# A change to a kernel

A Trainium2 kernel in Tile for eight cores. Each change is traced through the code before it is run; then its result is given, and at the end why.

## The inputs

From the reference program:

~~~python
kernel_name = 'mk_adj_preln_d1_adj_r2_7eca2c'
_drawn_inputs = setup_float32
def setup_float32(seed: int=0):
    np.random.seed(seed)
    _w = jnp.asarray
    def _rec_inputs():
        import jax
        import jax.numpy as jnp
        _gk = jax.random.key(0)
        x = -0.0002928 + 1 * jax.random.normal(jax.random.fold_in(_gk, 1), (8, 1024, 256), jnp.float32)
        _a = jax.random.bernoulli(jax.random.fold_in(_gk, 2), 0.00390625, (1024, 1024))
        _af = _a.astype(jnp.float32)
        adj = _af
        return (x, adj)
    x, adj = _rec_inputs()
    def _L0_gnn_setup():
        import jax, jax.numpy as jnp
        import numpy as np
        B, N, D, H = (4, 1024, 256, 8)
        HD = D // H
        key = jax.random.key(0)
        ks = jax.random.split(key, 10)
        x = jax.random.normal(ks[0], (B, N, D), dtype=jnp.float32)
        adj = (jax.random.uniform(ks[1], (N, N)) < 0.1).astype(jnp.float32)
        s = 1.0 / np.sqrt(D)
        Wq = jax.random.normal(ks[2], (D, D), dtype=jnp.float32) * s
        Wk = jax.random.normal(ks[3], (D, D), dtype=jnp.float32) * s
        Wv = jax.random.normal(ks[4], (D, D), dtype=jnp.float32) * s
        Wo = jax.random.normal(ks[5], (D, D), dtype=jnp.float32) * s
        bq = jnp.zeros((D,), jnp.float32)
        bk = jnp.zeros((D,), jnp.float32)
        bv = jnp.zeros((D,), jnp.float32)
        bo = jnp.zeros((D,), jnp.float32)
        return {'x': x, 'adj': adj, 'Wq': Wq, 'bq': bq, 'Wk': Wk, 'bk': bk, 'Wv': Wv, 'bv': bv, 'Wo': Wo, 'bo': bo}
    _L0_gnn_all = _L0_gnn_setup()
    _L0_gnn_in = {k: v for k, v in _L0_gnn_all.items() if k in ('Wq', 'bq', 'Wk', 'bk', 'Wv', 'bv', 'Wo', 'bo')}
    del _L0_gnn_all
    return {'x': x, 'adj': adj, 'L0_gnn_Wq': _L0_gnn_in['Wq'], 'L0_gnn_bq': _L0_gnn_in['bq'], 'L0_gnn_Wk': _L0_gnn_in['Wk'], 'L0_gnn_bk': _L0_gnn_in['bk'], 'L0_gnn_Wv': _L0_gnn_in['Wv'], 'L0_gnn_bv': _L0_gnn_in['bv'], 'L0_gnn_Wo': _L0_gnn_in['Wo'], 'L0_gnn_bo': _L0_gnn_in['bo']}
def setup_float32(seed=0):
    import zlib
    import numpy as np
    out = dict(_drawn_inputs(seed))
    spreads = {'L0_gnn_bq': (0.0, 0.664),
     'L0_gnn_bk': (0.0, 0.8),
     'L0_gnn_bv': (0.0, 0.1),
     'L0_gnn_bo': (0.0, 0.1)}
    factors = {}
    for name, (base, spread) in spreads.items():
        noise = np.random.default_rng([zlib.crc32(name.encode()), seed]).standard_normal(out[name].shape)
        drawn = base * np.exp(spread * noise) if base else spread * noise
        out[name] = jnp.asarray(drawn.astype(out[name].dtype))
    for name, factor in factors.items():
        out[name] = (out[name] * factor).astype(out[name].dtype)
    return out
def setup_inputs():
    return {k: jnp.asarray(v).astype(jnp.bfloat16) for k, v in setup_float32(0).items()}
~~~

## The kernel

This version passes the check below. Parts that the changes do not touch are left out, as marked.

~~~python
import math
import concourse.bass as bass
import concourse.tile as tile
from concourse import mybir
BF = mybir.dt.bfloat16
F32 = mybir.dt.float32
ACT = mybir.ActivationFunctionType
ALU = mybir.AluOpType
AX = mybir.AxisListType
N, D, H, HD = 1024, 256, 8, 32
NT = 8
EPS = 1e-5
SCALE = 1.0 / math.sqrt(HD)
CHUNKS = [(0, 2), (2, 2), (4, 2), (6, 1), (7, 1)]
# ... lines 15 to 20 stand in the diff
def kernel(tc, ins, outs):
    nc = tc.nc
    out = outs[0]
    with tc.sbuf_pool(name="const", bufs=1) as cp:
        oki, kept = fast(tc, ins, out, cp)
# ... lines 26 to 31 stand in the diff
    engines = {
        mybir.EngineType.PE, mybir.EngineType.DVE, mybir.EngineType.Activation, mybir.EngineType.Pool,
    }
    with (
        tc.sbuf_pool(name="work", bufs=2) as wp,
        tc.sbuf_pool(name="escore", bufs=EBUFS) as ep,
        tc.psum_pool(name="psS", bufs=2) as psS,
        tc.psum_pool(name="psX", bufs=2) as psX,
        tc.psum_pool(name="psA", bufs=1) as psA,
        tc.manual_schedule(engines=engines),
    ):
        xs = cp.tile([128, NT, D], BF, name="xs")
        xv = x[0].rearrange("(p t) d -> p t d", t=NT)
        W = {}
        for nm in ("Wq", "Wk", "Wv", "Wo"):
            W[nm] = cp.tile([128, 2, D], BF, name=nm)
        def loadw(eng, nm):
            eng.dma_start(out=W[nm][:], in_=ins["L0_gnn_" + nm].rearrange("(c p) e -> p c e", p=128))
        adjs = cp.tile([128, NT, N], BF, name="adjs")
        av_ = adj.rearrange("(p t) k -> p t k", t=NT)
        bqk = cp.tile([128, 3, 2], BF, name="bqk")
        bo = cp.tile([128, D], BF, name="bo")
        def loadb(eng, j, nm):
            eng.dma_start(out=bqk[:, j, :], in_=ins["L0_gnn_" + nm].rearrange("(c p) -> p c", p=128))
        nc.sync.dma_start(out=xs[:, 0:1, :], in_=xv[:, 0:1, :])
        nc.scalar.dma_start(out=xs[:, 1:2, :], in_=xv[:, 1:2, :])
# ... lines 58 to 60 left out
        nc.sync.dma_start(out=xs[:, 2:4, :], in_=xv[:, 2:4, :])
        loadw(nc.sync, "Wq")
        loadw(nc.sync, "Wk")
        nc.sync.dma_start(out=xs[:, 4:8, :], in_=xv[:, 4:8, :])
# ... lines 65 to 70 left out
        nc.sync.dma_start(out=bo[:], in_=ins["L0_gnn_bo"][:].partition_broadcast(128))
        ident = cp.tile([128, 128], BF, name="ident")
        onesf = cp.tile([128, 128], BF, name="onesf")
        onesn = cp.tile([128, 128], BF, name="onesn")
        nc.gpsimd.memset(onesf[:], 1.0)
        nc.gpsimd.affine_select(
            out=ident[:], in_=onesf[:], pattern=[[-1, 128]], compare_op=ALU.is_equal,
            fill=0.0, base=0, channel_multiplier=1,
        )
        zeros = cp.tile([128, 256], BF, name="zeros")
        nc.vector.memset(zeros[:], 0.0)
        epst = cp.tile([128, 1], F32, name="epst")
        nc.gpsimd.memset(epst[:], EPS)
        expo = cp.tile([128, 4], F32, name="expo")
        nc.gpsimd.memset(expo[:], -0.5)
        bqk32 = cp.tile([128, 3, 2], F32, name="bqk32")
        V = cp.tile([128, NT, H, VW], BF, name="V")
        nc.gpsimd.memset(V[:, :, :, HD : HD + 1], 1.0)
        nc.gpsimd.memset(onesn[:], 1.0 / N)
        hsum = cp.tile([128, 2, 8], BF, name="hsum")
        nc.gpsimd.memset(hsum[:], 0.0)
        for h in range(H):
            r = 32 * (h % 4)
            nc.gpsimd.memset(hsum[r : r + 32, h // 4, h : h + 1], 1.0)
        hT = cp.tile([128, 2, N], BF, name="hT")
        QT = cp.tile([128, 2, N], BF, name="QT")
        KT = cp.tile([128, 2, N], BF, name="KT")
        st = cp.tile([128, NT, 6], F32, name="st")
        mv = cp.tile([128, NT, 2], F32, name="mv")
        rstd = cp.tile([128, NT], F32, name="rstd")
        hn = cp.tile([128, NT, D], BF, name="hn")
        AT = cp.tile([128, NT, N], BF, name="AT")
        lone = cp.tile([128, NT], F32, name="lone")
# ... lines 104 to 125 stand in the diff
                begun.add(0)
                nc.tensor.matmul(
                    spare[0][:, 272:512], lhsT=zeros[:, 0:128], rhs=zeros[:, 0:240],
# ... lines 129 to 217 stand in the diff
        bndb = cp.tile([8, 1], BF, name="bndb")
        okm = cp.tile([1, 1], F32, name="okm")
        okall = cp.tile([1, 8], F32, name="okall")
        okf = cp.tile([1, 1], F32, name="okf")
        oki = cp.tile([1, 1], mybir.dt.int32, name="oki")
        def guard_sq(i, hg, half):
# ... lines 224 to 268 stand in the diff
                    kt = kt0 + kj
                    nc.tensor.matmul(
# ... lines 271 to 291 stand in the diff
            new = (ci, hg) not in accs
            if (ci, hg) in fresh:
                fresh.remove((ci, hg))
                new = True
            elif new:
                accs[ci, hg] = psA.tile([128, 512], F32, name=f"acc{hg}")
            acc = spare[0] = accs[ci, hg]
            for i in (2 * hp + 1, 2 * hp):
                for kj in range(4 // nt):
                    for q in range(nt):
                        o = q * 4 * VW + i * VW
                        nc.tensor.matmul(
                            acc[:, o : o + VW], lhsT=Es[k][:, i, kj, q * 128 : q * 128 + 128],
# ... lines 305 to 503 stand in the diff
    with (
        tc.sbuf_pool(name="fb", bufs=1) as fp,
        tc.sbuf_pool(name="fbw", bufs=1) as fw,
        tc.psum_pool(name="fbS", bufs=1) as fS,
        tc.psum_pool(name="fbX", bufs=1) as fX,
    ):
        mine = fp.tile([128, NT, D], BF, name="fmine")
        Qh = fp.tile([HD, H, N], BF, name="Qh")
        Kh = fp.tile([HD, H, N], BF, name="Kh")
        for h in range(H):
            r = 32 * (h % 4)
            nc.sync.dma_start(out=Qh[:, h, :], in_=QT[r : r + 32, h // 4, :])
            nc.sync.dma_start(out=Kh[:, h, :], in_=KT[r : r + 32, h // 4, :])
        with tc.For_i(0, NT) as t:
            madd = fw.tile([128, NT, 128], F32, name="madd")
            nc.vector.tensor_scalar(
                madd[:], adjs[:, bass.ds(t, 1), :].rearrange("q o (p t) -> q (o t) p", t=NT), 1.0, 1e9,
                ALU.subtract, ALU.mult,
            )
            on = fw.tile([128, D], BF, name="fon")
            for h in range(H):
                S = fS.tile([128, N], F32, name="fS")
                for c in range(2):
                    nc.tensor.matmul(
                        S[:, c * 512 : c * 512 + 512], lhsT=Qh[:, h, bass.ds(t * 128, 128)],
# ... lines 529 to 531 left out
                nc.vector.scalar_tensor_tensor(
                    sm[:], S[:], SCALE, madd[:].rearrange("q t p -> q (t p)"), ALU.mult, ALU.add
# ... lines 534 to 564 left out
        every = fp.tile([128, 8, NT, D], BF, name="fevery")
        with tc.collective(replica_groups=[list(range(8))], shared_outs=[every[:]], sems=1) as cc:
            inc = cc.remote_dma_broadcast_einops(
                every[:], mine[:], remote_sem=cc.sems[0], repeat="R p t d -> S p R t d"
            )
            cc.wait_inc(cc.sems[0], inc, acquire=[every[:]])
        nc.sync.dma_start(out=out.rearrange("r (p t) d -> p r t d", t=NT), in_=every[:])
~~~

## The check

Each version is built for the chip and then run in the instruction-level simulator with its race detector on. The run must end, and the outputs must be finite and agree with the reference within bounds. A version can fail by a data race, a semaphore race, a deadlock, NaN or inf, wrong values, a read of memory that it has not written, or a refusal by the build. The simulator fills memory that was never written with NaN and refuses most reads of bytes that still belong to an earlier tile. Tile gives a tile its slot at its first write; tiles of one tag take their slots in the order in which the code first writes them, while other ready work may be reordered; a deadlock over slots is found when the kernel is built.

## Change 1, to the kernel above

~~~diff
--- before.py
+++ after.py
@@ -15,6 +15,8 @@
 VW = HD + 1
 GROUPS = [(0, 1), (2,), (3,), (4,)]
 EBUFS = 8
+FLAG = 1
+T0 = 6600
 SAFE = 30.0
 def input_shard_spec():
     return {"x": (("core_a", "core_b", "hbm"), None, None)}
@@ -26,6 +28,75 @@
         ok = nc.values_load(oki[:], min_val=0, max_val=1)
         with tc.If(ok == 0):
             fallback(tc, out, *kept)
+class Task:
+    def __init__(self, eng, dur, prio, fn, deps, ring=None, frees=None, fixed=None, flex=False, after=0):
+        self.eng, self.dur, self.prio, self.fn, self.deps = eng, dur, prio, fn, deps
+        self.ring, self.frees, self.fixed, self.flex, self.after = ring, frees, fixed, flex, after
+        self.end = None
+def plan():
+    steps = []
+    for ci, (t0, nt) in enumerate(CHUNKS):
+        kts = range(0, NT, 4 // nt)
+        if ci == 0:
+            steps += [(ci, t0, nt, hg, kt0) for kt0 in kts for hg in range(2)]
+        else:
+            steps += [(ci, t0, nt, hg, kt0) for hg in range(2) for kt0 in kts]
+    ufirst = [2 * next(k for k, s in enumerate(steps) if s[0] == c) for c in range(len(CHUNKS))]
+    return ufirst, 2 * len(steps), steps, None
+def order(tasks):
+    free = {"pe": 400, "act": 2300, "dve": 2200, "pool": 2800, "dma": 0}
+    rings, ring_end, frees_left = [], {}, {}
+    for t in tasks:
+        if t.frees is not None:
+            frees_left[t.frees] = frees_left.get(t.frees, 0) + 1
+    todo, out, last_pe = list(tasks), [], 400
+    def ready(t, eng):
+        r = t.fixed if t.fixed is not None else 0
+        for d in t.deps:
+            if d.end is None:
+                return None
+            same = d.eng == eng
+            r = max(r, d.end + (0 if d.eng == "dma" else 60 if same else 220 if d.eng == "pe" else 160) + t.after)
+        if t.ring is not None and t.ring not in rings and len(rings) >= 2:
+            old = rings[-2]
+            if frees_left[old]:
+                return None
+            r = max(r, ring_end[old] + 160)
+        return r
+    while todo:
+        best = None
+        for t in todo:
+            opts = [(t.eng, t.dur if not isinstance(t.dur, tuple) else t.dur[0])]
+            if isinstance(t.eng, tuple):
+                opts = list(zip(t.eng, t.dur))
+            cand = None
+            for eng, dur in opts:
+                r = ready(t, eng)
+                if r is None:
+                    break
+                s = max(r, free[eng])
+                if cand is None or s + dur < cand[0] + cand[2]:
+                    cand = (s, eng, dur)
+            if cand and (best is None or (cand[0], t.prio) < (best[0], best[3].prio)):
+                best = (*cand, t)
+        s, eng, dur, t = best
+        if eng == "pe":
+            n = int((s - free["pe"] - 150) // 200) if free["pe"] < 60000 else 0
+            if n > 0:
+                out.append((free["pe"], "gap", min(n, 20)))
+        t.eng = eng
+        t.end = s + dur
+        if eng != "dma":
+            free[eng] = t.end
+        if t.ring is not None and t.ring not in rings:
+            rings.append(t.ring)
+        if t.frees is not None:
+            frees_left[t.frees] -= 1
+            ring_end[t.frees] = max(ring_end.get(t.frees, 0), t.end)
+        out.append((s, "task", t))
+        todo.remove(t)
+    out.sort(key=lambda e: e[0])
+    return [(k, t) for _, k, t in out]
 def fast(tc, ins, out, cp):
     nc = tc.nc
     x, adj = ins["x"], ins["adj"]
@@ -104,22 +175,17 @@
         diag = cp.tile([128, NT, 128], BF, name="diag")
         xr = cp.tile([128, NT, D], F32, name="xr")
         Vm = cp.tile([128, H * VW], BF, name="Vm")
-        def stats(t):
-            nc.vector.bn_stats(st[:, t, :], xs[:, t, :])
-        def aggr(t0, t1, eng):
-            sl = slice(t0, t1)
-            for t in range(t0, t1):
-                nc.vector.bn_aggr(mv[:, t, :], st[:, t, :])
-            if eng == "s":
-                nc.scalar.activation(rstd[:, sl], mv[:, sl, 1], ACT.Ln, bias=epst[:])
-                nc.scalar.activation(rstd[:, sl], rstd[:, sl], ACT.Exp, scale=-0.5)
-            else:
-                nc.gpsimd.tensor_scalar(rstd[:, sl], mv[:, sl, 1], EPS, None, ALU.add)
-                nc.gpsimd.tensor_tensor(rstd[:, sl], rstd[:, sl], expo[:, 0 : t1 - t0], ALU.pow)
-        def norm(t):
-            nc.vector.tensor_scalar(
-                hn[:, t, :], xs[:, t, :], mv[:, t, 0:1], rstd[:, t : t + 1], ALU.subtract, ALU.mult
-            )
+        spare = [psA.tile([128, 512], F32, name="acc0")]
+        tasks = []
+        V_, S_, G_, T_ = "dve", "act", "pool", "pe"
+        def add(eng, dur, prio, fn, deps=(), **kw):
+            t = Task(eng, dur, prio, fn, [d for d in deps if d is not None], **kw)
+            tasks.append(t)
+            return t
+        def due(u):
+            return T0 + 920 * u
+        def got(ns):
+            return add("dma", 0, 0, None, fixed=ns)
         def busy(n):
             for _ in range(n):
                 first = not begun
@@ -129,89 +195,177 @@
                     start=first, stop=False, skip_group_check=True,
                 )
         begun = set()
-        pts = {}
-        have_at, have_v = set(), set()
-        def flip(p, t):
-            if t == 2 * p:
-                pts[p] = psX.tile([128, 2, 256], BF, name="pt", tag="x")
+        tens = {}
+        x_in = {0: got(2250), 1: got(2750), 2: got(3250), 3: got(3250)}
+        x_in.update({t: x_in_rest for x_in_rest in [got(4900)] for t in range(4, 8)})
+        wq_in, wk_in, wv_in, wo_in, b_in = got(3700), got(4150), got(6900), got(12100), got(3800)
+        adj_in = {t: d for d, ts in ((got(6500), (0, 1)), (got(8500), (2, 3)), (got(11700), (4, 5, 6, 7))) for t in ts}
+        ident_in = got(2300)
+        def bias32():
+            nc.scalar.copy(bqk32[:, 0:2], bqk[:, 0:2])
+        t_bias = add(S_, 100, due(0) - 1200, bias32, [b_in])
+        t_stats, t_rstd, t_norm, t_h = {}, {}, {}, {}
+        for p in range(4):
+            base = due(4 * p) - (5200 if p == 0 else 6500)
+            def stats(t):
+                nc.vector.bn_stats(st[:, t, :], xs[:, t, :])
+            def aggr(t):
+                nc.vector.bn_aggr(mv[:, t, :], st[:, t, :])
+            def rstd_(p):
+                sl = slice(2 * p, 2 * p + 2)
+                nc.scalar.activation(rstd[:, sl], mv[:, sl, 1], ACT.Ln, bias=epst[:])
+                nc.scalar.activation(rstd[:, sl], rstd[:, sl], ACT.Exp, scale=-0.5)
+            def rstd_pool(p):
+                sl = slice(2 * p, 2 * p + 2)
+                nc.gpsimd.tensor_scalar(rstd[:, sl], mv[:, sl, 1], EPS, None, ALU.add)
+                nc.gpsimd.tensor_tensor(rstd[:, sl], rstd[:, sl], expo[:, 0:2], ALU.pow)
+            def norm(t):
+                nc.vector.tensor_scalar(
+                    hn[:, t, :], xs[:, t, :], mv[:, t, 0:1], rstd[:, t : t + 1], ALU.subtract, ALU.mult
+                )
+            def flip(p, t):
+                if t == 2 * p:
+                    tens["pt", p] = psX.tile([128, 2, 256], BF, name="pt", tag="x")
+                for kc in range(2):
+                    nc.tensor.transpose(
+                        tens["pt", p][:, kc, (t % 2) * 128 : (t % 2) * 128 + 128],
+                        hn[:, t, kc * 128 : kc * 128 + 128], ident[:],
+                    )
+            def relu(p):
+                nc.vector.tensor_scalar_max(hT[:, :, p * 256 : p * 256 + 256], tens.pop(("pt", p))[:], 0.0)
+            ag = []
+            for t in (2 * p, 2 * p + 1):
+                t_stats[t] = add(V_, 335, base, lambda t=t: stats(t), [x_in[t]])
+                ag.append(add(V_, 75, base + 400, lambda t=t: aggr(t), [t_stats[t]]))
+            if p < 2:
+                t_rstd[p] = add(S_, 450, base + 800, lambda p=p: rstd_(p), ag)
+            else:
+                t_rstd[p] = add(G_, 850, base + 800, lambda p=p: rstd_pool(p), ag)
+            fl = []
+            for t in (2 * p, 2 * p + 1):
+                t_norm[t] = add(V_, 256, base + 2200, lambda t=t: norm(t), [t_rstd[p]])
+                fl.append(add(T_, 130, base + 2800, lambda p=p, t=t: flip(p, t), [t_norm[t], ident_in],
+                              ring=(("pt", p))))
+            t_h[p] = add(V_, 331, base + 3200, lambda p=p: relu(p), fl, frees=("pt", p))
+        t_q, t_k, t_v = {}, {}, {}
+        def proj_mm(key, p, nm, hg):
+            if key not in tens:
+                tens[key] = psX.tile([128, 2, 256], F32, name="ps_p", tag="x")
             for kc in range(2):
-                nc.tensor.transpose(
-                    pts[p][:, kc, (t % 2) * 128 : (t % 2) * 128 + 128],
-                    hn[:, t, kc * 128 : kc * 128 + 128], ident[:],
-                )
-        def relu(p):
-            nc.vector.tensor_scalar_max(hT[:, :, p * 256 : p * 256 + 256], pts.pop(p)[:], 0.0)
-        def proj(p, what, eng):
+                nc.tensor.matmul(
+                    tens[key][:, (nm, hg) != key[2], :], lhsT=W[nm][:, kc, hg * 128 : hg * 128 + 128],
+                    rhs=hT[:, kc, p * 256 : p * 256 + 256], start=kc == 0, stop=kc == 1,
+                )
+        def proj_out(key, p, nm, hg, eng):
+            dst, b = (QT, 0) if nm == "Wq" else (KT, 1)
+            src = tens[key][:, (nm, hg) != key[2], :]
             cs = slice(p * 256, p * 256 + 256)
-            ps = psX.tile([128, len(what), 256], F32, name="ps_p", tag="x")
+            if eng == V_:
+                nc.vector.tensor_scalar_add(dst[:, hg, cs], src, bqk32[:, b, hg : hg + 1])
+            else:
+                nc.scalar.activation(dst[:, hg, cs], src, ACT.Identity, bias=bqk32[:, b, hg : hg + 1])
+        def project(p, what, need, engs):
+            key = ("proj", p, what[0])
             for j, (nm, hg) in enumerate(what):
-                for kc in range(2):
-                    nc.tensor.matmul(
-                        ps[:, j, :], lhsT=W[nm][:, kc, hg * 128 : hg * 128 + 128],
-                        rhs=hT[:, kc, cs], start=kc == 0, stop=kc == 1,
-                    )
-            for j, (nm, hg) in enumerate(what):
-                dst, b = (QT, 0) if nm == "Wq" else (KT, 1)
-                if eng[j] == "v":
-                    nc.vector.tensor_scalar_add(dst[:, hg, cs], ps[:, j, :], bqk32[:, b, hg : hg + 1])
-                else:
-                    nc.scalar.activation(dst[:, hg, cs], ps[:, j, :], ACT.Identity, bias=bqk32[:, b, hg : hg + 1])
-        def projv(p):
-            psv = psX.tile([128, 2, D], F32, name="ps_v", tag="x")
-            for j in range(2):
-                t = 2 * p + j
-                for kc in range(2):
-                    nc.tensor.matmul(
-                        psv[:, j, :], lhsT=hT[:, kc, t * 128 : t * 128 + 128], rhs=W["Wv"][:, kc, :],
-                        start=kc == 0, stop=kc == 1,
-                    )
-            have_v.add(p)
+                mm = add(T_, 230, need[j] - 1000, lambda nm=nm, hg=hg: proj_mm(key, p, nm, hg),
+                         [t_h[p], wq_in if nm == "Wq" else wk_in], ring=key)
+                o = add(engs[j], 392 if engs[j] == V_ else 400, need[j] - 500,
+                        lambda nm=nm, hg=hg, e=engs[j]: proj_out(key, p, nm, hg, e), [mm, t_bias], frees=key)
+                (t_q if nm == "Wq" else t_k)[p, hg] = o
+        project(0, (("Wq", 0), ("Wk", 0)), (due(0), due(0)), (V_, S_))
+        project(0, (("Wq", 1), ("Wk", 1)), (due(2), due(2)), (V_, V_))
+        for p in range(1, 4):
+            project(p, (("Wk", 0), ("Wk", 1)), (due(4 * p), due(4 * p + 2)), (V_, V_))
+        ufirst, U, steps, hold = plan()
+        for ci, p in ((1, 1), (2, 2), (3, 3)):
+            project(p, (("Wq", 0), ("Wq", 1)), (due(ufirst[ci]) - 2000, due(ufirst[ci]) - 1000), (V_, V_))
+        def projv_mm(p, j):
+            if j == 0:
+                tens["v", p] = psX.tile([128, 2, D], F32, name="ps_v", tag="x")
+            t = 2 * p + j
+            for kc in range(2):
+                nc.tensor.matmul(
+                    tens["v", p][:, j, :], lhsT=hT[:, kc, t * 128 : t * 128 + 128], rhs=W["Wv"][:, kc, :],
+                    start=kc == 0, stop=kc == 1,
+                )
+        def projv_out(p):
             o = V[:, 2 * p : 2 * p + 2, :, 0:HD].rearrange("p t h d -> p (t h) d")
-            nc.vector.tensor_copy(o, psv[:].rearrange("p t (h d) -> p (t h) d", d=HD))
-        def adj_t(t, half):
-            ks = range(4 * half, 4 * half + 4)
-            pa = psX.tile([128, 4, 128], BF, name="pa", tag="x")
-            for kt in ks:
-                nc.tensor.transpose(pa[:, kt - ks[0], :], adjs[:, t, bass.ds(kt, 128, step=NT)], ident[:])
-            have_at.add((t, half))
-            nc.vector.tensor_copy(AT[:, ks[0] : ks[0] + 4, t * 128 : t * 128 + 128], pa[:])
-        def degree(t0, nt):
-            ps = psX.tile([128, nt], F32, name="ps_deg", tag="x")
-            for j in range(nt):
-                q0 = (t0 + j) * 128
-                for kt in range(NT):
-                    nc.tensor.matmul(
-                        ps[:, j : j + 1], lhsT=AT[:, kt, q0 : q0 + 128], rhs=onesf[:, 0:1],
-                        start=kt == 0, stop=kt == NT - 1,
-                    )
-            nc.vector.tensor_single_scalar(lone[:, t0 : t0 + nt], ps[:], 0.0, ALU.is_equal)
+            nc.vector.tensor_copy(o, tens.pop(("v", p))[:].rearrange("p t (h d) -> p (t h) d", d=HD))
+        for p in range(4):
+            mm = [
+                add(T_, 230, due(4 * p + 5), lambda p=p, j=j: projv_mm(p, j), [t_h[p], wv_in], ring=("v", p))
+                for j in range(2)
+            ]
+            t_v[p] = add(V_, 600, due(4 * p + 6), lambda p=p: projv_out(p), mm, frees=("v", p))
+        t_at, t_diag = {}, {}
+        def adj_mm(t, half):
+            tens["at", t, half] = pa = psX.tile([128, 4, 128], BF, name="pa", tag="x")
+            for j in range(4):
+                nc.tensor.transpose(pa[:, j, :], adjs[:, t, bass.ds(4 * half + j, 128, step=NT)], ident[:])
+        def adj_out(t, half):
+            nc.vector.tensor_copy(
+                AT[:, 4 * half : 4 * half + 4, t * 128 : t * 128 + 128], tens.pop(("at", t, half))[:]
+            )
+        def degree_mm(t):
+            tens["deg", t] = ps = psX.tile([128, 1], F32, name="ps_deg", tag="x")
+            for kt in range(NT):
+                nc.tensor.matmul(
+                    ps[:], lhsT=AT[:, kt, t * 128 : t * 128 + 128], rhs=onesf[:, 0:1],
+                    start=kt == 0, stop=kt == NT - 1,
+                )
+        def degree_out(t):
+            nc.vector.tensor_single_scalar(lone[:, t : t + 1], tens.pop(("deg", t))[:], 0.0, ALU.is_equal)
+        def degree_diag(t):
+            nc.gpsimd.tensor_tensor(
+                diag[:, t, :], ident[:], lone[:, t : t + 1].to_broadcast([128, 128]), ALU.mult
+            )
+        for ci, (t0, nt) in enumerate(CHUNKS):
             for t in range(t0, t0 + nt):
-                nc.gpsimd.tensor_tensor(
-                    diag[:, t, :], ident[:], lone[:, t : t + 1].to_broadcast([128, 128]), ALU.mult
-                )
-        mean_ps = []
-        def mean_v(part):
+                need = due(ufirst[ci] + 1 + (3 if ci == 0 else -2) + 2 * (t - t0))
+                for half in range(2):
+                    mm = add(T_, 260, need - 800, lambda t=t, half=half: adj_mm(t, half), [adj_in[t], ident_in],
+                             ring=("at", t, half))
+                    t_at[t, half] = add(V_, 331, need - 400, lambda t=t, half=half: adj_out(t, half), [mm],
+                                        frees=("at", t, half))
+                need = due(ufirst[ci] + 6)
+                mm = add(T_, 260, need, lambda t=t: degree_mm(t), [t_at[t, 0], t_at[t, 1]], ring=("deg", t))
+                o = add(V_, 75, need + 300, lambda t=t: degree_out(t), [mm], frees=("deg", t))
+                t_diag[t] = add(G_, 300, need + 800, lambda t=t: degree_diag(t), [o])
+        def mean_mm(part):
             if part == 0:
-                mean_ps.append(psX.tile([128, H * VW], F32, name="ps_m", tag="x"))
-            for t in range(4 * part, 4 * part + 4):
-                nc.tensor.matmul(
-                    mean_ps[0][:], lhsT=onesn[:], rhs=V[:, t].rearrange("p h d -> p (h d)"),
+                tens["mean"] = psX.tile([128, H * VW], F32, name="ps_m", tag="x")
+            for t in range(2 * part, 2 * part + 2):
+                nc.tensor.matmul(
+                    tens["mean"][:], lhsT=onesn[:], rhs=V[:, t].rearrange("p h d -> p (h d)"),
                     start=t == 0, stop=t == NT - 1,
                 )
-            if part == 1:
-                nc.vector.tensor_copy(Vm[:], mean_ps[0][:])
+        mm = [
+            add(T_, 240, due(18), lambda part=part: mean_mm(part), [t_v[p] for p in range(4)], ring="mean")
+            for part in range(4)
+        ]
+        t_mean = add(V_, 340, due(19), lambda: nc.vector.tensor_copy(Vm[:], tens.pop("mean")[:]), mm, frees="mean")
         cb = cp.tile([128, D], F32, name="cb")
-        def out_bias():
-            nc.gpsimd.tensor_copy(bqk32[:, 2], bqk[:, 2])
-            bvb = cp.tile([128, 2, 128], BF, name="bvb")
+        bvb = cp.tile([128, 2, 128], BF, name="bvb")
+        bo_in = got(12500)
+        def bvb_():
             for c in range(2):
                 nc.vector.tensor_scalar_mul(bvb[:, c, :], onesf[:], bqk32[:, 2, c : c + 1])
-            psc = psX.tile([128, D], F32, name="psc", tag="x")
+        def cb_mm():
+            tens["cb"] = psX.tile([128, D], F32, name="psc", tag="x")
             for c in range(2):
-                nc.tensor.matmul(psc[:], lhsT=bvb[:, c, :], rhs=W["Wo"][:, c, :], start=c == 0, stop=c == 1)
-            nc.vector.tensor_tensor(cb[:], psc[:], bo[:], ALU.add)
-        def residual(t):
-            nc.gpsimd.tensor_tensor(xr[:, t, :], xs[:, t, :], cb[:], ALU.add)
+                nc.tensor.matmul(tens["cb"][:], lhsT=bvb[:, c, :], rhs=W["Wo"][:, c, :], start=c == 0, stop=c == 1)
+        t1 = add(G_, 130, due(20), lambda: nc.gpsimd.tensor_copy(bqk32[:, 2], bqk[:, 2]), [bo_in])
+        t1 = add(V_, 300, due(21), bvb_, [t1])
+        t1 = add(T_, 230, due(21), cb_mm, [t1, wo_in], ring="cb")
+        t_cb = add(V_, 335, due(22), lambda: nc.vector.tensor_tensor(cb[:], tens.pop("cb")[:], bo[:], ALU.add), [t1],
+                   frees="cb")
+        t_xr = {}
+        for ci, (t0, nt) in enumerate(CHUNKS):
+            for t in range(t0, t0 + nt):
+                t_xr[t] = add(
+                    G_, 640, due(ufirst[ci] + 8 * nt + 6),
+                    lambda t=t: nc.gpsimd.tensor_tensor(xr[:, t, :], xs[:, t, :], cb[:], ALU.add), [t_cb],
+                )
         sqr = cp.tile([128, 2, 2, N], BF, name="sqr")
         nrm = cp.tile([8, 2, 2], F32, name="nrm")
         bnd = cp.tile([8, 2], F32, name="bnd")
@@ -224,45 +378,49 @@
             src = (QT, KT)[i]
             sl = slice(half * 512, half * 512 + 512)
             nc.gpsimd.tensor_tensor(sqr[:, i, hg, sl], src[:, hg, sl], src[:, hg, sl], ALU.mult)
-        def guard_sum(i, half):
-            ps = psX.tile([8, 512], F32, name="ps_g", tag="x")
+        def guard_mm(i, half):
+            tens["g", i, half] = ps = psX.tile([8, 512], F32, name="ps_g", tag="x")
             for hg in range(2):
                 nc.tensor.matmul(
                     ps[:], lhsT=hsum[:, hg, :], rhs=sqr[:, i, hg, half * 512 : half * 512 + 512],
                     start=hg == 0, stop=hg == 1,
                 )
-            nc.vector.reduce_max(nrm[:, i, half : half + 1], ps[:], axis=AX.X)
+        def guard_max(i, half):
+            nc.vector.reduce_max(nrm[:, i, half : half + 1], tens.pop(("g", i, half))[:], axis=AX.X)
         def guard_bound():
             nc.vector.tensor_tensor(bnd[:], nrm[:, :, 0], nrm[:, :, 1], ALU.max)
             nc.vector.tensor_tensor(bndb[:], bnd[:, 0:1], bnd[:, 1:2], ALU.mult)
-            ps = psX.tile([1, 8], F32, name="ps_b", tag="x")
+        def guard_row():
+            tens["gb"] = ps = psX.tile([1, 8], F32, name="ps_b", tag="x")
             nc.tensor.matmul(ps[:], lhsT=bndb[:], rhs=ident[0:8, 0:8], start=True, stop=True)
-            nc.vector.reduce_max(okm[:], ps[:], axis=AX.X)
         def guard_flag():
             nc.vector.tensor_single_scalar(okall[:], okall[:], (SAFE / SCALE) ** 2, ALU.is_le)
             nc.vector.tensor_reduce(okf[:], okall[:], axis=AX.X, op=ALU.min)
             nc.vector.tensor_copy(oki[:], okf[:])
-        steps = []
-        for ci, (t0, nt) in enumerate(CHUNKS):
-            kts = range(0, NT, 4 // nt)
-            if ci == 0:
-                steps += [(ci, t0, nt, hg, kt0) for kt0 in kts for hg in range(2)]
-            else:
-                steps += [(ci, t0, nt, hg, kt0) for hg in range(2) for kt0 in kts]
-        U = 2 * len(steps)
-        ufirst = [2 * next(k for k, s in enumerate(steps) if s[0] == c) for c in range(len(CHUNKS))]
-        left = {}
-        for s in steps:
-            left[s[0], s[3]] = left.get((s[0], s[3]), 0) + 2
-        accs, Es = {}, {}
+        gm = []
+        for i in (1, 0):
+            for half in range(2):
+                need = due(26 if i == 1 else 36) + 3000 * half
+                src = t_k if i == 1 else t_q
+                sq = [
+                    add(G_, 1107, need, lambda i=i, hg=hg, half=half: guard_sq(i, hg, half),
+                        [src[p, hg] for p in (2 * half, 2 * half + 1)])
+                    for hg in range(2)
+                ]
+                mm = add(T_, 450, need + 2500, lambda i=i, half=half: guard_mm(i, half), sq, ring=("g", i, half))
+                gm.append(add(V_, 600, need + 3000, lambda i=i, half=half: guard_max(i, half), [mm],
+                              frees=("g", i, half)))
+        t1 = add(V_, 150, due(44), guard_bound, gm)
+        t1 = add(T_, 60, due(44), guard_row, [t1], ring="gb")
+        t_ok = add(V_, 80, due(44), lambda: nc.vector.reduce_max(okm[:], tens.pop("gb")[:], axis=AX.X), [t1], frees="gb")
+        accs, Es = {(0, 0): spare[0]}, {}
+        fresh = {(0, 0)}
         def scores(u):
             k, hp = divmod(u, 2)
             ci, t0, nt, hg, kt0 = steps[k]
             ktn, nq = 4 // nt, nt * 128
             qs = slice(t0 * 128, t0 * 128 + nq)
-            if hp == 0:
-                Es[k] = ep.tile([128, 4, ktn, nq], BF, name="E")
-            S = psS.tile([128, 2, ktn, nq], F32, name="S", tag="s")
+            tens["S", u] = S = psS.tile([128, 2, ktn, nq], F32, name="S", tag="s")
             for kj in range(ktn):
                 for j in range(2):
                     r = 32 * (hp * 2 + j)
@@ -271,21 +429,24 @@
                         S[:, j, kj, :], lhsT=KT[r : r + 32, hg, kt * 128 : kt * 128 + 128],
                         rhs=QT[r : r + 32, hg, qs], start=True, stop=True, tile_position=(r, 0),
                     )
-            nc.scalar.activation(Es[k][:, 2 * hp : 2 * hp + 2], S[:], ACT.Exp, scale=SCALE)
-        def masked(u):
+        def expo_(u):
             k, hp = divmod(u, 2)
+            ci, t0, nt, hg, kt0 = steps[k]
+            if hp == 0:
+                Es[k] = ep.tile([128, 4, 4 // nt, nt * 128], BF, name="E")
+            nc.scalar.activation(Es[k][:, 2 * hp : 2 * hp + 2], tens.pop(("S", u))[:], ACT.Exp, scale=SCALE)
+        def masked(u, a, b, eng):
+            k = u // 2
             ci, t0, nt, hg, kt0 = steps[k]
             ktn, nq = 4 // nt, nt * 128
             E = Es[k]
             am = AT[:, kt0 : kt0 + ktn, t0 * 128 : t0 * 128 + nq]
-            a, b = 2 * hp, 2 * hp + 2
-            if hp == 0 and u < U - 6:
-                nc.gpsimd.tensor_tensor(E[:, 0], E[:, 0], am, ALU.mult)
-                a = 1
-            nc.vector.tensor_tensor(
-                E[:, a:b], E[:, a:b], am.unsqueeze(1).to_broadcast([128, b - a, ktn, nq]), ALU.mult
-            )
-            return 335 if b - a == 1 else 602
+            if eng == G_:
+                nc.gpsimd.tensor_tensor(E[:, a], E[:, a], am, ALU.mult)
+            else:
+                nc.vector.tensor_tensor(
+                    E[:, a:b], E[:, a:b], am.unsqueeze(1).to_broadcast([128, b - a, ktn, nq]), ALU.mult
+                )
         def attend(u):
             k, hp = divmod(u, 2)
             ci, t0, nt, hg, kt0 = steps[k]
@@ -305,199 +466,145 @@
                             rhs=V[:, kt0 + kj, hg * 4 + i, :], start=new, stop=False, skip_group_check=True,
                         )
                         new = False
-            if hp == 1:
-                Es.pop(k)
-            left[ci, hg] -= 1
-            return left[ci, hg] == 0
-        ons, oTs, mines = {}, {}, {}
-        def finish1(ci, hg):
+        t_exp, t_att, t_fill = {}, {}, {}
+        t_on = {}
+        for u in range(U):
+            k, hp = divmod(u, 2)
+            ci, t0, nt, hg, kt0 = steps[k]
+            kps = sorted({(kt0 + j) // 2 for j in range(4 // nt)})
+            qps = sorted({(t0 + j) // 2 for j in range(nt)})
+            deps = [t_k[p, hg] for p in kps] + [t_q[p, hg] for p in qps]
+            if u >= 2:
+                deps.append(t_exp[u - 2])
+            t_fill[u] = add(T_, 350, due(u) - 900, lambda u=u: scores(u), deps)
+            deps = [t_fill[u]] + ([t_exp[u - 1]] if u else [])
+            if hp == 0 and k >= EBUFS:
+                deps += [t_att[2 * (k - EBUFS)], t_att[2 * (k - EBUFS) + 1]]
+            t_exp[u] = add(S_, 904, due(u), lambda u=u: expo_(u), deps)
+            ats = [t_at[t, h] for t in range(t0, t0 + nt) for h in sorted({(kt0 + j) // 4 for j in range(4 // nt)})]
+            late = 2500 if u < U - 8 else 0
+            if hp == 0:
+                ms = [
+                    add((V_, G_) if u < U - 6 else V_, (335, 1107), due(u + 1) + late,
+                        lambda e=V_, u=u: masked(u, 0, 1, e), [t_exp[u]] + ats, flex=True),
+                    add(V_, 335, due(u + 1) + late, lambda u=u: masked(u, 1, 2, V_), [t_exp[u]] + ats),
+                ]
+            else:
+                ms = [add(V_, 602, due(u + 1) + late, lambda u=u: masked(u, 2, 4, V_), [t_exp[u]] + ats)]
+            vs = [t_v[p] for p in kps]
+            t_att[u] = add(T_, 250, due(u + 2) + 2 * late, lambda u=u: attend(u), ms + vs)
+            t_att[u].acc = (ci, hg)
+        def f1_mm(ci, hg):
             t0, nt = CHUNKS[ci]
-            acc = accs.pop((ci, hg))
             for q in range(nt):
                 nc.tensor.matmul(
-                    acc[:, q * 4 * VW : (q + 1) * 4 * VW], lhsT=diag[:, t0 + q, :],
+                    accs[ci, hg][:, q * 4 * VW : (q + 1) * 4 * VW], lhsT=diag[:, t0 + q, :],
                     rhs=Vm[:, hg * 4 * VW : (hg + 1) * 4 * VW], start=False, stop=True, skip_group_check=True,
                 )
-            a4 = acc[:, 0 : nt * 4 * VW].rearrange("p (q h d) -> p q h d", q=nt, d=VW)
-            rec = wp.tile([128, nt, 4], F32, name="rec")
-            nc.vector.reciprocal(rec[:], a4[:, :, :, HD])
-            on = ons[ci, hg] = wp.tile([128, nt, 4, HD], BF, name=f"on{hg}")
+        def a4(ci, hg):
+            nt = CHUNKS[ci][1]
+            return accs[ci, hg][:, 0 : nt * 4 * VW].rearrange("p (q h d) -> p q h d", q=nt, d=VW)
+        def f1_rec(ci, hg):
+            rec = tens["rec", ci, hg] = wp.tile([128, CHUNKS[ci][1], 4], F32, name="rec")
+            nc.vector.reciprocal(rec[:], a4(ci, hg)[:, :, :, HD])
+        def f1_on(ci, hg):
+            nt = CHUNKS[ci][1]
+            on = tens["on", ci, hg] = wp.tile([128, nt, 4, HD], BF, name=f"on{hg}")
             nc.vector.tensor_tensor(
-                on[:], a4[:, :, :, 0:HD], rec[:].unsqueeze(3).to_broadcast([128, nt, 4, HD]), ALU.mult
+                on[:], a4(ci, hg)[:, :, :, 0:HD],
+                tens.pop(("rec", ci, hg))[:].unsqueeze(3).to_broadcast([128, nt, 4, HD]), ALU.mult,
             )
-        def finish2(ci, hg):
-            t0, nt = CHUNKS[ci]
-            on = ons.pop((ci, hg))
-            pt = psX.tile([128, nt * 128], BF, name="ptO", tag="x")
+        def f2_mm(ci, hg):
+            nt = CHUNKS[ci][1]
+            on = tens.pop(("on", ci, hg))
+            pt = tens["ptO", ci, hg] = psX.tile([128, nt * 128], BF, name="ptO", tag="x")
             for q in range(nt):
                 nc.tensor.transpose(
                     pt[:, q * 128 : q * 128 + 128], on[:, q].rearrange("p h d -> p (h d)"), ident[:]
                 )
-            oT = oTs[ci, hg] = wp.tile([128, nt * 128], BF, name=f"oT{hg}")
-            nc.vector.tensor_copy(oT[:], pt[:])
+        def f2_out(ci, hg):
+            oT = tens["oT", ci, hg] = wp.tile([128, CHUNKS[ci][1] * 128], BF, name=f"oT{hg}")
+            nc.vector.tensor_copy(oT[:], tens.pop(("ptO", ci, hg))[:])
         group_of = {ci: g for g, cs in enumerate(GROUPS) for ci in cs}
-        def finish3(ci, q):
-            t0, nt = CHUNKS[ci]
+        mines = {}
+        def f3_mm(ci, q):
+            tens["po", ci, q] = po = psX.tile([128, D], F32, name="po", tag="x")
+            for hg in range(2):
+                nc.tensor.matmul(
+                    po[:], lhsT=tens["oT", ci, hg][:, q * 128 : q * 128 + 128], rhs=W["Wo"][:, hg, :],
+                    start=hg == 0, stop=hg == 1,
+                )
+        def f3_out(ci, q):
+            t = CHUNKS[ci][0] + q
             g = group_of[ci]
             g0 = CHUNKS[GROUPS[g][0]][0]
-            gn = sum(CHUNKS[c][1] for c in GROUPS[g])
-            if g not in mines:
-                mines[g] = cp.tile([128, gn, D], BF, name=f"mine{g}")
-            po = psX.tile([128, D], F32, name="po", tag="x")
-            for hg in range(2):
-                nc.tensor.matmul(
-                    po[:], lhsT=oTs[ci, hg][:, q * 128 : q * 128 + 128], rhs=W["Wo"][:, hg, :],
-                    start=hg == 0, stop=hg == 1,
-                )
-            t = t0 + q
-            nc.vector.tensor_tensor(mines[g][:, t - g0, :], po[:], xr[:, t, :], ALU.add)
+            nc.vector.tensor_tensor(mines[g][:, t - g0, :], tens.pop(("po", ci, q))[:], xr[:, t, :], ALU.add)
+        opened = {}
+        def enter(g):
+            every = cp.tile([128, 8, mines[g].shape[1], D], BF, name=f"every{g}")
+            flag = [okall[:]] if g == FLAG else []
+            block = tc.collective(replica_groups=[list(range(8))], shared_outs=[every[:]] + flag, sems=1)
+            opened[g] = block, block.__enter__(), every, flag
         def share(g):
             g0 = CHUNKS[GROUPS[g][0]][0]
-            mine = mines[g]
-            gn = mine.shape[1]
-            every = cp.tile([128, 8, gn, D], BF, name=f"every{g}")
-            flag = [okall[:]] if g == 0 else []
-            with tc.collective(replica_groups=[list(range(8))], shared_outs=[every[:]] + flag, sems=1) as cc:
-                inc = cc.remote_dma_broadcast_einops(
-                    every[:], mine[:], remote_sem=cc.sems[0], repeat="R p t d -> S p R t d"
-                )
-                if flag:
-                    inc += cc.remote_dma_broadcast_einops(
-                        okall[:], okm[:], remote_sem=cc.sems[0], repeat="R p f -> S p (R f)"
-                    )
-                cc.wait_inc(cc.sems[0], inc, acquire=[every[:]] + flag)
+            block, cc, every, flag = opened.pop(g)
+            inc = cc.remote_dma_broadcast_einops(
+                every[:], mines[g][:], remote_sem=cc.sems[0], repeat="R p t d -> S p R t d"
+            )
+            if flag:
+                inc += cc.remote_dma_broadcast_einops(
+                    okall[:], okm[:], remote_sem=cc.sems[0], repeat="R p f -> S p (R f)"
+                )
+            cc.wait_inc(cc.sems[0], inc, acquire=[every[:]] + flag)
+            block.__exit__(None, None, None)
+            gn = mines[g].shape[1]
             ov = out.rearrange("r (p t) d -> p r t d", t=NT)
             nc.sync.dma_start(out=ov[:, :, g0 : g0 + gn, :], in_=every[:])
-        spare = [psA.tile([128, 512], F32, name="acc0")]
-        accs[0, 0] = spare[0]
-        fresh = {(0, 0)}
-        busy(18)
-        stats(0)
-        stats(1)
-        aggr(0, 2, "s")
-        nc.scalar.copy(bqk32[:, 0:2], bqk[:, 0:2])
-        stats(2)
-        stats(3)
-        for t in (0, 1):
-            norm(t)
-            flip(0, t)
-        aggr(2, 4, "s")
-        busy(2)
-        stats(4)
-        relu(0)
-        stats(5)
-        proj(0, (("Wq", 0), ("Wk", 0)), "vs")
-        queue = []
-        def at(slot, due, pe, dve, f, *a):
-            queue.append((slot, due, pe, dve, f, a))
-        kk = (("Wk", 0), ("Wk", 1))
-        qq = (("Wq", 0), ("Wq", 1))
-        at(0, 1, 850, 660, proj, 0, (("Wq", 1), ("Wk", 1)), "vv")
-        at(0, 9, 0, 510, lambda: (norm(2), norm(3)))
-        at(1, 9, 430, 330, lambda: (flip(1, 2), flip(1, 3), relu(1)))
-        at(1, 9, 0, 900, lambda: (stats(6), stats(7), aggr(4, 8, "p")))
-        at(2, 3, 850, 660, proj, 1, kk, "vv")
-        at(3, 9, 0, 510, lambda: (norm(4), norm(5)))
-        at(3, 9, 430, 330, lambda: (flip(2, 4), flip(2, 5), relu(2)))
-        at(4, 9, 430, 330, adj_t, 0, 0)
-        at(4, 9, 430, 330, adj_t, 0, 1)
-        at(5, 7, 850, 660, proj, 2, kk, "vv")
-        at(6, 9, 430, 330, adj_t, 1, 0)
-        at(6, 9, 430, 330, adj_t, 1, 1)
-        at(7, 9, 0, 510, lambda: (norm(6), norm(7)))
-        at(8, 11, 430, 330, lambda: (flip(3, 6), flip(3, 7), relu(3)))
-        at(9, 11, 850, 660, proj, 3, kk, "vv")
-        for p in range(4):
-            at(10 + p, 99, 850, 600, projv, p)
-        at(12, 15, 850, 660, proj, 1, qq, "vv")
-        at(16, 99, 430, 330, adj_t, 2, 0)
-        at(16, 99, 430, 330, adj_t, 2, 1)
-        at(17, 20, 450, 80, degree, 0, 2)
-        at(17, 99, 430, 330, adj_t, 3, 0)
-        at(17, 99, 430, 330, adj_t, 3, 1)
-        for j in range(2):
-            at(18, 20, 850, 300 * j, mean_v, j)
-        at(20, 99, 430, 500, out_bias)
-        for t in range(0, 2):
-            at(21, 99, 0, 0, residual, t)
-        for p in (2, 3):
-            at(22, ufirst[p] - 1, 850, 660, proj, p, qq, "vv")
-        for hg in range(2):
-            for half in range(2):
-                at(23, 99, 0, 0, guard_sq, 1, hg, half)
-        at(24, 99, 450, 80, degree, 2, 2)
-        for ci in range(2, len(CHUNKS)):
-            t0, nt = CHUNKS[ci]
-            s0 = ufirst[ci]
-            for t in range(t0, t0 + nt):
-                for half in range(2):
-                    at(s0 - 5 * nt, s0 + 1, 430, 330, adj_t, t, half)
-            at(s0, s0 + 6, 230 * nt, 80, degree, t0, nt)
-        for t in range(2, 8):
-            at(28 + 3 * t, 99, 0, 0, residual, t)
-        for hg in range(2):
-            for half in range(2):
-                at(26 + 2 * hg + half, 99, 0, 0, guard_sq, 0, hg, half)
-        for half in range(2):
-            at(28 + half, 99, 850, 540, guard_sum, 1, half)
-            at(31 + half, 99, 850, 540, guard_sum, 0, half)
-        at(34, 99, 50, 300, guard_bound)
-        queue.sort(key=lambda e: e[0])
-        todo = []
-        masks, attends = [], []
-        shared = set()
-        u = 0
-        while u < U or masks or attends or queue or todo:
-            if u < U:
-                scores(u)
-                masks.append(u)
-            pe, dve = 500, 900
-            first = True
-            if u >= U:
-                pe = dve = 10**9
-            for src in (todo, queue):
-                while src and (
-                    (src[0][0] <= u and (first or (pe >= src[0][2] and dve >= src[0][3])))
-                    or any(e[1] <= u for e in src)
-                ):
-                    _, _, p, d, f, a = src.pop(0)
-                    f(*a)
-                    pe -= p
-                    dve -= d
-                    first = False
-            while masks and (masks[0] <= u - 2 or u >= U):
-                _, t0, nt, _, _ = steps[masks[0] // 2]
-                if not all((t, h) in have_at for t in range(t0, t0 + nt) for h in range(2)):
-                    break
-                cost = 335 if masks[0] % 2 == 0 else 602
-                if dve < cost // 2 and u - masks[0] < 2 * EBUFS - 4:
-                    break
-                j = masks.pop(0)
-                dve -= masked(j)
-                attends.append((u + 2, j))
-            while attends and (attends[0][0] <= u or u >= U):
-                if max(steps[attends[0][1] // 2][4] + 1, 1) // 2 not in have_v:
-                    break
-                if pe < 120 and u - attends[0][1] < 2 * EBUFS - 3:
-                    break
-                _, j = attends.pop(0)
-                pe -= 250
-                if attend(j):
-                    ci, hg = steps[j // 2][0], steps[j // 2][3]
-                    finish1(ci, hg)
-                    dve -= 450
-                    todo.append((u + 3, 999, 210, 200, finish2, (ci, hg)))
-                    if hg == 1:
-                        for q in range(CHUNKS[ci][1]):
-                            todo.append((u + 5, 999, 430, 335, finish3, (ci, q)))
-                        g = group_of[ci]
-                        if ci == GROUPS[g][-1]:
-                            todo.append((u + 7, 999, 0, 0, share, (g,)))
-                            if g == 0:
-                                todo.append((u + 12, 999, 0, 230, guard_flag, ()))
-            if u < U - 1 and pe > 0:
-                busy(min(2, max(0, (pe + 150) // 200)))
-            u += 1
+        ready = {}
+        before = None
+        for ci, (t0, nt) in enumerate(CHUNKS):
+            g = group_of[ci]
+            if g not in mines:
+                mines[g] = cp.tile([128, sum(CHUNKS[c][1] for c in GROUPS[g]), D], BF, name=f"mine{g}")
+            last = ufirst[ci] + 16 // (2 // nt) - 1
+            need = due(last + 4) + (2500 if ci < len(CHUNKS) - 1 else -3000)
+            t_o = []
+            for hg in range(2):
+                mine_att = [t for t in t_att.values() if t.acc == (ci, hg)]
+                m = add(T_, 60 * nt + 50, need, lambda ci=ci, hg=hg: f1_mm(ci, hg),
+                        mine_att + [t_mean] + [t_diag[t] for t in range(t0, t0 + nt)])
+                r = add(V_, 110 * nt, need, lambda ci=ci, hg=hg: f1_rec(ci, hg), [m])
+                on = add(V_, 170 * nt, need, lambda ci=ci, hg=hg: f1_on(ci, hg), [r])
+                t_on[ci, hg] = on
+                f = add(T_, 60 * nt + 50, need, lambda ci=ci, hg=hg: f2_mm(ci, hg), [on, ident_in], ring=("ptO", ci, hg))
+                t_o.append(add(V_, 70 + 130 * nt, need, lambda ci=ci, hg=hg: f2_out(ci, hg), [f],
+                               frees=("ptO", ci, hg)))
+            outs_ = []
+            for q in range(nt):
+                m = add(T_, 230, need, lambda ci=ci, q=q: f3_mm(ci, q), t_o + [wo_in], ring=("po", ci, q))
+                outs_.append(add(V_, 335, need, lambda ci=ci, q=q: f3_out(ci, q), [m, t_xr[t0 + q]],
+                                 frees=("po", ci, q)))
+            ready.setdefault(g, []).extend(outs_)
+            if ci == GROUPS[g][-1]:
+                en = add(G_, 400, need - 5000, lambda g=g: enter(g), [t_att[last - 4], before])
+                sh = add(G_, 600, need, lambda g=g: share(g), [en] + ready[g] + ([t_ok] if g == FLAG else []))
+                before = sh
+                if g == FLAG:
+                    add(V_, 230, due(U - 6), guard_flag, [sh], after=6000)
+        for t in t_att.values():
+            ci, hg = t.acc
+            if ci and (ci - 1, hg) in t_on:
+                t.deps.append(t_on[ci - 1, hg])
+        gap_at = 0
+        busy(1)
+        for kind, t in order(tasks):
+            if kind == "gap":
+                busy(t)
+            elif t.fn:
+                if t.flex:
+                    t.fn(t.eng)
+                else:
+                    t.fn()
     return oki, (adjs, QT, KT, V, xr, W["Wo"], ident)
 def fallback(tc, out, adjs, QT, KT, V, xr, Wo, ident):
     nc = tc.nc
~~~

### Trace

1. The diff, in order.
   - New constants `FLAG`, `T0`. New `Task`, `plan`, `order`: a Python planner with a PSUM ring model, no device code.
   - Stats, norm, flip, projection, adjacency, degree, mean, bias and residual become tasks. They use tag "x" of `psX`, with handles in `tens`.
   - Guard split into `guard_sq`, `guard_mm`, `guard_max`, `guard_row`, `guard_flag`.
   - `scores` writes S; the new `expo_` creates E; `masked` takes a range and an engine; `attend` loses its bookkeeping.
   - Finish split into `f1_*`, `f2_*`, `f3_*` (`psA`, `wp`, "x").
   - The collective is split into `enter` and `share`; the flag moves from group 0 to group 1.
   - The hand loop is replaced by emission in `order(tasks)`.

2. Does emission keep producers before readers? `ready` returns None until each dep has `end`; otherwise `r = max(r, d.end + ...)`. Each engine's `free` advances, and the final sort is by start. A dependent starts after its producer's end, so it is emitted later. DMA tasks have no function; all loads are traced before any task. The remaining question is whether each `deps` list covers its reads.

3. The deps against the reads.
   - `scores(0)`: ci 0, t0 0, nt 2, kt0 0, so kps=[0], qps=[0], giving `t_k[0,0]` and `t_q[0,0]`. Both come from the first `project(0, ...)`.
   - A middle trip: chunk 1 starts at step 8, so ufirst is 16. Unit 16 has t0=2 and qps=[1]; `t_q[1,0]` comes from the loop `((1, 1), (2, 2), (3, 3))`.
   - The last: chunks have 16, 16, 16, 8, 8 units, so U=64. Unit 63 has t0=7, kt0=4, kps=[2,3], qps=[3]; all exist.
   - `masked` lists `t_at` halves `(kt0 + j) // 4`, and half h of `adj_out` writes kt 4h to 4h+3. `attend` lists masks and `t_v`.
   - `f1_mm` lists all its attends, `t_mean` and `t_diag`. `f3_out` lists `t_xr`, hence `t_cb`. `guard_sq` on a half of 512 columns lists p=2·half and 2·half+1, which are 256 columns each.
   No read is left before its write.

4. Tile creation order. `flip` creates `pt` only when `t == 2 * p`; could t=2p+1 be first? Both norms hang on the same `t_rstd[p]` with equal priority, and the strict `<` keeps the earlier listed one. Norm 2p thus ends first, and on a PE tie flip 2p also wins. `projv_mm` j=0 and `mean_mm` part 0 have deps identical to their siblings and come first in the list. `proj_mm` creates on demand. The index `(nm, hg) != key[2]` is a bool, False for the first pair and True for the second, an int in Python: 0 and 1 of a size-2 dim.

5. The ring of `psX`, bufs=2. A third ring needs `frees_left[rings[-2]]` at zero and starts 160 past its end, so its readers precede it in program order. Can the planner find nothing ready, leaving `best` None? A ring's frees would have to wait on an unopened ring. The one such chain is `f3_out` ← `t_xr` ← `t_cb` ← ring "cb". `cb_mm` is ready some time after 12500, once the Pool copy and `bvb_` are done; `f3_mm` waits for chunk 0's attends and the mean. With exps of 904 from about 6600, unit 15 cannot finish before roughly 20000, so cb likely opens earlier. Likely closed by these numbers.

6. PSUM space. S is [128,2,512] F32, 4 KiB, 2 banks, times 2 is 4. "x" is at most 2 KiB, 2 banks. `acc0`, `acc1` take 2. Total 8 of 8, as the Trainium skill's PSUM page gives eight banks of 2 KiB.

7. Accumulators. Attends of one group can come out of unit order; does a late `start` wipe sums? `new` is evaluated at emission, so whichever attend is first carries start, and later ones do not. By the PSUM page, start clears the bits of the whole bank and a later write without it overwrites where the bit is clear, so disjoint heads are sound. A new acc for chunk 1 takes chunk 0's slot, and the appended dep `t_on[ci - 1, hg]` puts the last reader first.

8. Does `busy` touch a dead accumulator? `spare[0]` is the acc of the last emitted attend. A slot passes to a successor only inside an attend that itself sets `spare[0]`. The columns 272:512 lie above 264 = 2·4·33. Before any attend, `busy(1)` starts the bank, and the `fresh` entry makes the first real attend start it again. PE writes while DVE reads the same bank are ordered by Tile's bank tracking.

9. S and E. `t_fill[u]` waits on `t_exp[u-2]`, and exps are chained, so two S slots suffice. E for k=8 waits on attends 0 and 1; for k=31 on 46 and 47. `Es` entries are not popped, but a release hangs on accessors, all emitted by then. The flexible mask resolves `t.eng`: Pool multiplies E[:,0] in SBUF, DVE E[:,1:2], disjoint bytes; for u≥58 the engine is DVE and `t.dur[0]` is used.

10. `wp`, bufs=2. `rec` for chunk ci+1 comes after `t_on[ci, hg]`, through the attends. `on0` for ci+2 has no listed dep on `f2_mm(ci, 0)`. Could it be emitted first, leaving a slot wait on a later release? That needs an f2 transpose postponed past a further chunk of at least eight exps, over 7000 ns, with an earlier priority. The same margin covers `oT0` against `f3_mm`. Closed by a large margin, not by an edge.

11. The collective. `en` takes `before`, the previous `share`, so only one block is open at a time. The mine tiles are made before emission. `every` is fresh per group, so a ready signal at `enter` exposes bytes nobody uses. `okall` is exposed only for g=1, and its first local reader is `guard_flag`, after `wait_inc(... acquire=[every[:]] + flag)`. `okm` comes from `t_ok`, a dep of that share. The output DMA follows `__exit__`. Could cores block each other? All emit the same sequence, and sends precede the wait. Other engines' instructions are now traced inside the open block; whether the builder accepts that is not printed.

12. The flag. Waiting until group 1 moves `oki` later, yet `guard_flag` is a task of `fast`, so it is traced before `values_load`. The values kept for the fallback are all written.

13. Forecast. No missing producer, slot cycle or bank fault emerged. The riskiest new access is peers' writes into `every` and `okall` after an early `enter`; fresh tiles, the `before` chain and the acquire on `wait_inc` close it. Residual doubt rests on the manually entered block and the margins of step 10. A pass is expected.

Verdict before the run: it passes the check (chance of passing: 75 in 100).

### Result

The version passed the check.

## Why change 1 passed

A near version read memory that it had not written, or went out of bounds:

~~~text
concourse.bass_interp.WorkerFailure: Worker process crashed during simulation: 1 (exit code 1), 2 (exit code 1), 3 (exit code 1), 4 (exit code 1), 5 (exit code 1), 7 (exit code 1)
Worker 1 raised RuntimeError: Attempt to read data for sbuf tensor mine3_189 (id: 48) accessed memory that's uninitialized
(The other workers' errors are in this exception's `raised`, and on stderr.)
~~~

From that version to this one (the hunks that bear on the fault; one other is left out):

~~~diff
--- before.py
+++ after.py
@@ -580,7 +585,9 @@
                 outs_.append(add(V_, 335, need, lambda ci=ci, q=q: f3_out(ci, q), [m, t_xr[t0 + q]],
                                  frees=("po", ci, q)))
-            ready.setdefault(g, []).extend(outs_ if g < len(GROUPS) - 1 else t_o)
+            ready.setdefault(g, []).extend(outs_)
             if ci == GROUPS[g][-1]:
-                sh = add(G_, 1100, need, lambda g=g: share(g), ready[g] + ([t_ok] if g == FLAG else []))
+                en = add(G_, 400, need - 5000, lambda g=g: enter(g), [t_att[last - 4], before])
+                sh = add(G_, 600, need, lambda g=g: share(g), [en] + ready[g] + ([t_ok] if g == FLAG else []))
+                before = sh
                 if g == FLAG:
                     add(V_, 230, due(U - 6), guard_flag, [sh], after=6000)
~~~

The easiest place to break is the read of `mines[g]` by the broadcast in `share`. Emission follows planned start times, so only the listed deps put the writer, `f3_out`, ahead of that read. Here `ready.setdefault(g, []).extend(outs_)` collects every `f3_out` of the group, and `sh` takes `[en] + ready[g]`. By `ready`, a task starts no earlier than each dep's end, so the final sort emits every write first.

The near version had `outs_ if g < len(GROUPS) - 1 else t_o`. With four groups, the exception is g = 3 alone, chunk 4. Its share then waited only for the two `f2_out` tasks, while `f3_out` still needed `f3_mm` after them. Nothing then kept the share behind the add that fills `mine3`. The message shows that it was emitted first: it names `mine3_189` and says "uninitialized", and `f3_out` is the only writer of that tile. A tracer that follows code order cannot supply a write traced later.

The printed planner decides the order of emission, but adds no wait. That a read is made to wait only for writes traced before it is Tile's rule, since Tile builds its dependencies from the accesses it has already seen; the message agrees with it. The split into `enter` and `share` does not bear on that fault: `en` takes `t_att[last - 4]` and `before` as deps, not the `f3_out` of chunk 4.

On a chip. No chip run of this version is shown, and a pass in the simulator leaves that open.

The trace in hindsight. The forecast was right, but the deciding line was not tested. Step 2 gives the mechanism; step 3 ends "No read is left before its write" without listing `share`'s read of `mines`. Step 11 says only that the mine tiles "are made before emission", which is not that they are written. `ready[g]` with `outs_` closes that and is never quoted.

Step 1: "Guard split into `guard_sq`" and, in the same list, `guard_flag` is false: both stand unchanged; `guard_sum` and `guard_bound` were split. Its "They use tag "x" of `psX`" is also too wide: the stats, norm and residual tasks touch no PSUM. The counts hold when redone: 16, 64, 46 and 47, 264, eight banks.

Steps 5 and 10 rest on estimated times; step 11 left open whether the builder accepts a block entered by hand. The pass settles these for the build and the simulator only.

To carry over. When a hand-written loop becomes a dependency-driven emission, check for each broadcast that its dep list holds the tasks that write the source tile, the last group included, and not the tasks one stage earlier.
